# Two masked attention layers, quantised feed-forward and loss-routed expert adapters

A Trainium2 kernel in raw Bass, and a series of changes to it. Each change is traced through the code, then its result is given.

The kernel runs 8 iterations, each over IB = 8 blocks of 128 rows in two chunks of four, with one `Fori` loop per engine. The tensor engine transposes, projects, scores and mixes in the PSUM tiles `S`, `T`, `V` and `O`. The scalar engine copies, exponentiates and writes the high parts of `packed`. The vector engine takes statistics, normalises, writes the low parts and masks, while gpsimd computes `rstd`, subtracts row maxima and gathers expert weights, and sync loads inputs and copies `packed` into `qst` and `kst`. Each `Signal` is primed with its count per iteration, so `done` waits for an index of this iteration and `past` for one of the previous; `claim` makes the tensor engine wait for the last recorded reader of a PSUM tile before it writes the tile again.

## The inputs

The reference program's inputs, by name, type and shape:

~~~text
x: float32 [64, 128, 256]
ctx_1024: float32 [64, 128, 256]
_lenS2: int32 [64]
mask_Bx1xSxS2_if1: int32 [64, 1, 128, 128]
L0_xattn_w_q: float32 [256, 256]
L0_xattn_b_q: float32 [256]
L0_xattn_w_k: float32 [256, 256]
L0_xattn_b_k: float32 [256]
L0_xattn_w_v: float32 [256, 256]
L0_xattn_b_v: float32 [256]
L0_xattn_w_o: float32 [256, 256]
L0_xattn_b_o: float32 [256]
L0_ffn_W1: float32 [1024, 256]
L0_ffn_b1: float32 [1024]
L0_ffn_W2: float32 [256, 1024]
L0_ffn_b2: float32 [256]
L1_xattn_W_q: float32 [256, 256]
L1_xattn_W_k: float32 [256, 256]
L1_xattn_W_v: float32 [256, 256]
L1_xattn_W_o: float32 [256, 256]
L1_ffn_W_base: float32 [256, 256]
L1_ffn_b_base: float32 [256]
L1_ffn_Wd1: float32 [8, 256, 64]
L1_ffn_bd1: float32 [8, 64]
L1_ffn_Wd2: float32 [8, 64, 256]
L1_ffn_bd2: float32 [8, 256]
L1_ffn_Wa_down: float32 [8, 256, 64]
L1_ffn_ba_down: float32 [8, 64]
L1_ffn_Wa_up: float32 [8, 64, 256]
L1_ffn_ba_up: float32 [8, 256]
~~~

## The kernel

This version passes the check below. Parts that the changes do not touch are left out, as marked.

~~~python
from contextlib import ExitStack
import numpy as np
import concourse.bass as bass
from concourse import mybir
F32 = mybir.dt.float32
F16 = mybir.dt.float16
BF16 = mybir.dt.bfloat16
I32 = mybir.dt.int32
U32 = mybir.dt.uint32
ALU = mybir.AluOpType
ACT = mybir.ActivationFunctionType
AX = mybir.AxisListType
RADD = bass.bass_isa.ReduceOp.add
P = 128
B = 64
D = 256
KD = D // P
H = 16
HD = D // H
F = 1024
KF = F // P
E = 8
R = 64
CB = 4
NC = 2
IB = CB * NC
ITERS = B // IB
CT = CB * P
UNITS = 2 * IB
UH = H // 2
PAIRS = H // 2
LAG = 3
EPS = 1e-5
HUGE = 3e38
ROUND = 1.5 * 2.0 ** 23
SCALE = 0.25
FILL = (-4e9, -4e6)
def carry(eng, tally):
    eng.sem_inc(tally, 1)
def part_index(l, c, j, m):
    return ((2 * l + 1 - j) * NC + c) * KD + m
class Signal:
    def __init__(self, sem, per):
        self.sem, self.per = sem, per
    def prime(self, eng):
        eng.sem_inc(self.sem, self.per)
    def done(self, eng, it, n):
        eng.wait_ge(self.sem, it * self.per + (self.per + n + 1))
    def past(self, eng, it, n):
        eng.wait_ge(self.sem, it * self.per + (n + 1))
    def slot(self, eng, it, n, slots):
        if n >= slots:
            self.done(eng, it, n - slots)
        else:
            self.past(eng, it, self.per + n - slots)
def build(nc, x, ctx_in, lens, mask, wq0, bq0, wk0, bk0, wv0, bv0, wo0, bo0, w1t, b1, w2t, b2,
          wq1, wk1, wv1, wo1, w_base, b_base, wd1, bd1, wd2, bd2, wa_down, ba_down, wa_up, ba_up,
          out):
    with ExitStack() as ctx:
        def sb(name, shape, dt):
            return ctx.enter_context(nc.sbuf_tensor(name, shape, dt))
        def pb(name, shape):
            return ctx.enter_context(nc.psum_tensor(name, shape, F32))
        def sem(name):
            return ctx.enter_context(nc.semaphore(name))
# ... lines 66 to 127 left out
        S = [pb(f"psS{k}", [P, 1024]) for k in range(2)]
        T = [pb(f"psT{k}", [P, 512]) for k in range(2)]
        V = pb("psV", [P, 512])
        O = pb("psO", [P, 512])
        def signal(name, per):
            return Signal(sem(name), per)
# ... lines 134 to 150 left out
        xT_copied = signal("xT_copied", 4 * NC)
        qk_high = signal("qk_high", 2 * NC * 2 * KD)
        exp_done = signal("exp_done", 2 * UNITS)
        probsT_copied = signal("probsT_copied", 4 * UNITS)
# ... lines 155 to 162 left out
        normed = signal("normed", 4 * IB)
        qk_low = signal("qk_low", 2 * NC * 2 * KD)
        v_copied = signal("v_copied", 2 * IB)
        masked = signal("masked", 2 * UNITS)
# ... lines 167 to 182 left out
        shifted = signal("shifted", 2 * UNITS)
        STACK = 16 * (4 * 4 + 8 * 4)
        GATHER = 16 * 4 * CB
        x_loaded, ctx_loaded, mask_loaded = sem("x_loaded"), sem("ctx_loaded"), sem("mask_loaded")
        stacked = [sem(f"stacked{c}") for c in range(NC)]
        gathered = sem("gathered")
        stored = [sem(f"stored{c}") for c in range(NC)]
        w_loaded, ffn_w_loaded = sem("w_loaded"), sem("ffn_w_loaded")
        wd2_loaded = sem("wd2_loaded")
        consts_set, consts_ready = sem("consts_set"), sem("consts_ready")
        zeros_set, gamma_part, gamma_sum = sem("zeros_set"), sem("gamma_part"), sem("gamma_sum")
        quant, staged_free = sem("quant"), sem("staged_free")
        dve_tally, pool_tally = sem("dve_tally"), sem("pool_tally")
        xv = x.rearrange("b s d -> s b d")
        cv = ctx_in.rearrange("b s d -> s b d")
        mv_dram = mask.rearrange("b o q k -> q (b o) k")
        outv = out.rearrange("b s d -> s b d")
        def rows(w):
            return w.rearrange("(k p) n -> p k n", p=P)
        def col(b):
            return b.rearrange("(k p) -> p k", p=P)
        def everywhere(b):
            return b.rearrange("(a n) -> a n", a=1).to_broadcast([P, D])
        WEIGHTS = [(ctx_w[:], rows(src)) for ctx_w, src in (
            (wk[0], wk0), (wv[0], wv0), (wq[0], wq0), (wo[0], wo0), (wk[1], wk1), (wv[1], wv1),
# ... lines 208 to 217 left out
        N_W = len(WEIGHTS)
        N_ZEROS = 3
        block = ctx.enter_context(nc.Block())
        @block.sync
        def _(sp):
            n_ffn = 0
            for dst, src in ((w1_ld.rearrange("p (k f) -> p k f", k=KD), w1t.rearrange("(k p) f -> p k f", p=P)),
                             (w2_ld.rearrange("p (k d) -> p k d", k=KF), w2t.rearrange("(k p) d -> p k d", p=P))):
                sp.dma_start(dst, src).then_inc(ffn_w_loaded, 16)
                n_ffn += 1
            sp.wait_ge(zeros_set, N_ZEROS)
            with nc.allow_non_contiguous_dma(reason="biases, one or a few for each partition, once"):
                for dst, src in WEIGHTS:
                    sp.dma_start(dst, src).then_inc(w_loaded, 16)
            with sp.Fori(0, ITERS) as it:
                probsT_ready.past(sp, it, 4 * UNITS - 1)
                sp.dma_start(ctx_ld, cv[:, bass.ds(it * IB, IB), :]).then_inc(ctx_loaded, 16)
                sp.dma_start(x_ld, xv[:, bass.ds(it * IB, IB), :]).then_inc(x_loaded, 16)
                mixed_ready.past(sp, it, 2 * IB - 1)
                sp.dma_start(mask_ld, mv_dram[:, bass.ds(it * IB, IB), :]).then_inc(mask_loaded, 16)
                for l in range(2):
                    for c in range(NC):
                        if l == 0:
                            scores_ready.past(sp, it, UNITS + 8 * c + 7)
                        else:
                            scores_ready.done(sp, it, 8 * c + 7)
                            ffn_ready.done(sp, it, 0)
                        for j, dst in ((1, kst), (0, qst)):
                            qk_high.done(sp, it, part_index(l, c, j, KD - 1))
                            qk_low.done(sp, it, part_index(l, c, j, KD - 1))
                            hi, lo = packed[:, c, j, 0], packed[:, c, j, 1]
                            for quad in range(4):
                                src = (hi, hi, lo, lo)[quad] if j == 0 else (hi, lo, hi, lo)[quad]
                                if j == 0:
                                    for r in range(4):
                                        sp.dma_start(qst[32 * quad:32 * quad + 32, c, r:PAIRS:4, :],
                                                     src[32 * r:32 * r + 32]).then_inc(stacked[c], 16)
                                else:
                                    for r in range(8):
                                        s = r % 2
                                        sp.dma_start(
                                            kst[32 * quad + 16 * s:32 * quad + 16 * s + 16, c, r // 2:PAIRS:4, s, :],
                                            src[16 * r:16 * r + 16]).then_inc(stacked[c], 16)
            sp.wait_ge(stored[0], 16 * (ITERS + 1))
            sp.wait_ge(stored[1], 16 * (ITERS + 1))
        @block.gpsimd
        def _(pool):
            for s in (veps_ready, rstd_ready, bias_added, shifted):
                s.prime(pool)
            nc.gpsimd.memset(ident[:], 0.0).then_inc(consts_set, 1)
            nc.gpsimd.memset(sel[:], 0.0).then_inc(consts_set, 1)
            nc.gpsimd.memset(ones[:], 1.0).then_inc(consts_ready, 1)
            nc.gpsimd.memset(mhalf[:], -0.5).then_inc(consts_ready, 1)
            nc.gpsimd.iota(kpos[:], pattern=[[1, P]], base=0, channel_multiplier=0,
                           allow_small_or_imprecise_dtypes=True).then_inc(consts_ready, 1)
            pool.wait_ge(consts_set, 2)
            nc.gpsimd.affine_select(out=ident[:], in_=ident[:], compare_op=ALU.not_equal, fill=1.0,
                                    base=0, pattern=[[-1, P]], channel_multiplier=1).then_inc(consts_ready, 1)
            nc.gpsimd.memset(sel[:, 0, 0:HD], 1.0).then_inc(consts_ready, 1)
            nc.gpsimd.memset(sel[:, 1, HD:2 * HD], 1.0).then_inc(consts_ready, 1)
            for w in range(2):
                pool.wait_ge(gamma_part, w + 1)
                nc.gpsimd.partition_all_reduce(gam[:, 2 + w:3 + w], gam[:, w:w + 1], P, RADD).then_inc(gamma_sum, 1)
            pool.wait_ge(w_loaded, 16 * N_W)
            pool.wait_ge(consts_ready, 7)
            def rstd_of(it, s, c):
                moments.done(pool, it, (s * NC + c) * CB + CB - 1)
                if s:
                    normed.done(pool, it, ((s - 1) * NC + c) * CB + CB - 1)
                else:
                    normed.past(pool, it, (3 * NC + c) * CB + CB - 1)
                b0 = c * CB
                carry(pool, pool_tally)
                nc.gpsimd.tensor_scalar(veps[:, b0:b0 + CB], mv[:, b0:b0 + CB, 1], EPS, None, ALU.add)\
                    .then_inc(veps_ready.sem, 1)
                veps_ready.done(pool, it, s * NC + c)
                nc.gpsimd.tensor_tensor(rstd[:, b0:b0 + CB], veps[:, b0:b0 + CB], mhalf[:, 0:CB], ALU.pow)\
                    .then_inc(rstd_ready.sem, 1)
            with pool.Fori(0, ITERS) as it:
                pool.wait_ge(x_loaded, it * 16 + 16)
                for c in range(NC):
                    pool.wait_ge(stored[c], it * 16 + 16)
                    nc.gpsimd.tensor_tensor(xr[:, c * CB:c * CB + CB, :], x_ld[:, c * CB:c * CB + CB, :],
                                            bob[:].unsqueeze(1).to_broadcast([P, CB, D]), ALU.add)\
                        .then_inc(bias_added.sem, 1)
                    rstd_of(it, 0, c)
                for l in range(2):
                    for u in range(UNITS):
                        g = UNITS * l + u
                        max_done.done(pool, it, g)
                        nc.gpsimd.tensor_tensor(sm[:, g % 4], sm[:, g % 4],
                                                mx[:, g % 4].unsqueeze(2).to_broadcast([P, UH, P]),
                                                ALU.subtract).then_inc(shifted.sem, 1)
                    for c in range(NC):
                        rstd_of(it, 2 * l + 1, c)
                    if l == 0:
                        for c in range(NC):
                            normed.done(pool, it, (NC + c) * CB + CB - 1)
                            blk = xr[:, c * CB:c * CB + CB, :]
                            nc.gpsimd.tensor_tensor(blk, blk, b2b[:].unsqueeze(1).to_broadcast([P, CB, D]),
                                                    ALU.add).then_inc(bias_added.sem, 1)
                        for c in range(NC):
                            rstd_of(it, 2, c)
                for c in range(NC):
                    for b in range(CB):
                        expert_found.done(pool, it, c * CB + b)
                        if b == 0:
                            if c:
                                up_ready.done(pool, it, c - 1)
                            else:
                                up_ready.past(pool, it, NC - 1)
                        carry(pool, pool_tally)
                        e = pool.value_load(lidx[0:1, c * CB + b, 0:1], min_val=0, max_val=E - 1)
                        pool.dma_start(dws[:, b], wa_down[bass.ds(e, 1)].rearrange("a (k p) r -> p (a k) r", p=P))\
                            .then_inc(gathered, 16)
                        with nc.allow_non_contiguous_dma(reason="64 biases, one for each partition"):
                            pool.dma_start(das[:, b:b + 1], ba_down[bass.ds(e, 1)].rearrange("a r -> r a"))\
                                .then_inc(gathered, 16)
                        pool.dma_start(ups[0:R, b, :], wa_up[bass.ds(e, 1)].rearrange("a r d -> (a r) d"))\
                            .then_inc(gathered, 16)
                        pool.dma_start(ups[R:R + 1, b, :], ba_up[bass.ds(e, 1)]).then_inc(gathered, 16)
                pool.nop()
        @block.scalar
        def _(act):
            for s in (ctxT_copied, xT_copied, qk_high, exp_done, probsT_copied, h_relu, hd_relu,
                      squared, a_relu):
                s.prime(act)
            for c in range(NC):
                act.sem_inc(stored[c], 16)
                act.sem_inc(stacked[c], 16)
            act.wait_ge(w_loaded, 16 * N_W)
            def store(it, c):
                y_ready.done(act, it, c)
                act.dma_start(outv[:, bass.ds(it * IB + c * CB, CB), :],
                              xr[:, c * CB:c * CB + CB, :]).then_inc(stored[c], 16)
            def copy_xT(it, s, c):
# ... lines 354 to 358 left out
                elif s == 2:
                    h_ready.done(act, it, 4 * c + 3)
                else:
                    q_ready.done(act, it, NC + c)
                if s == 1:
                    nc.scalar.activation(xs16[c][:, 0].rearrange("p k t -> p (k t)"), S[0][:], ACT.Copy)\
                        .then_inc(xT_copied.sem, 1)
                else:
                    nc.scalar.activation(xT[c][:].rearrange("p k t -> p (k t)"), S[0][:], ACT.Copy)\
                        .then_inc(xT_copied.sem, 1)
            def high_parts(it, l, c, j):
                (k_ready if j else q_ready).done(act, it, 2 * l + c)
                if j:
                    act.wait_ge(stacked[c], (it * 2 + l) * STACK + 16)
                    if l:
                        ffn_ready.done(act, it, 1)
                    else:
                        recon_ready.past(act, it, NC * E - 1)
                src = S[0] if j else S[1]
                for m in range(KD):
                    nc.scalar.activation(packed[:, c, j, 0, m], src[:, m * CT:m * CT + CT], ACT.Identity,
                                         bias=bqk[:, l, j, m:m + 1]).then_inc(qk_high.sem, 1)
            def attention(it, l):
                for t in range(UNITS + LAG):
                    if 2 <= t < UNITS + 2:
                        g = UNITS * l + t - 2
                        shifted.done(act, it, g)
                        nc.scalar.activation(sm[:, g % 4], sm[:, g % 4], ACT.Exp, scale=SCALE)\
                            .then_inc(exp_done.sem, 1)
                    if t >= LAG:
                        u = t - LAG
                        g = UNITS * l + u
                        if g >= 2:
                            mixed_ready.done(act, it, g // 2 - 1)
                        else:
                            mixed_ready.past(act, it, 2 * IB - 1)
                            bound_ready.done(act, it, 0)
                        for q in range(2):
                            probsT_ready.done(act, it, 2 * g + q)
                            nc.scalar.activation(pT[:, u % 2, 4 * q:4 * q + 4].rearrange("p h t -> p (h t)"),
                                                 T[q][:], ACT.Copy).then_inc(probsT_copied.sem, 1)
# ... lines 400 to 454 left out
        def _(dve):
            for s in (bound_part, bound_ready, stats_done, moments, normed, qk_low, v_copied, masked,
                      max_done, recip_done, attT_ready, att_added, x_low, h_high, h_low, ffn_added,
                      diffed, loss_out, best_loss, expert_found, y_ready):
# ... lines 459 to 461 left out
            nc.vector.memset(v2[:], 0.0).then_inc(quant, 1)
            nc.vector.memset(aT[R:R + 2, :], 1.0).then_inc(consts_ready, 1)
            dve.wait_ge(ffn_w_loaded, 32)
            n = 1
            for w, ld in enumerate((w1_ld, w2_ld)):
                nc.vector.tensor_reduce(gam[:, w:w + 1], ld, AX.X, ALU.add, apply_absolute_value=True)\
                    .then_inc(gamma_part, 1)
            for w, (ld, dst) in enumerate(((w1_ld, w1q), (w2_ld, w2q))):
# ... lines 470 to 490 left out
            dve.wait_ge(quant, n + 2)
            dve.wait_ge(consts_ready, 7)
            def statistics(it, s, b):
                n = s * IB + b
                c = b // CB
                if s == 0:
                    src = x_ld
                    dve.wait_ge(x_loaded, it * 16 + 16)
                else:
                    src = xr
                    if s == 2:
                        ffn_added.done(dve, it, c)
                    else:
                        att_added.done(dve, it, IB * (s // 2) + b)
                moments.slot(dve, it, n, IB)
                nc.vector.bn_stats(stats[:, b], src[:, b, :]).then_inc(stats_done.sem, 1)
            def aggregate(it, s, b):
                n = s * IB + b
                stats_done.done(dve, it, n)
                normed.slot(dve, it, n, IB)
                carry(dve, dve_tally)
                nc.vector.bn_aggr(mv[:, b], stats[:, b]).then_inc(moments.sem, 1)
            def normalise(it, s, c):
                rstd_ready.done(dve, it, s * NC + c)
                xT_ready.slot(dve, it, s * NC + c, NC)
                for b in range(CB):
                    src = (x_ld if s == 0 else xr)[:, c * CB + b, :]
                    k = c * CB + b
                    nc.vector.tensor_scalar(xn[c][:, b], src, mv[:, k, 0:1], rstd[:, k:k + 1], ALU.subtract,
                                            ALU.mult).then_inc(normed.sem, 1)
            def low_parts(it, l, c, j):
                src = S[0] if j else S[1]
                for m in range(KD):
                    qk_high.done(dve, it, part_index(l, c, j, m))
                    nc.vector.scalar_tensor_tensor(out=packed[:, c, j, 1, m], in0=src[:, m * CT:m * CT + CT],
                                                   scalar=bqk[:, l, j, m:m + 1], in1=packed[:, c, j, 0, m],
                                                   op0=ALU.add, op1=ALU.subtract).then_inc(qk_low.sem, 1)
            def values(it, l, c):
                v_ready.done(dve, it, 2 * l + c)
                mixed_ready.slot(dve, it, l * IB + c * CB + CB - 1, IB)
                for b in range(CB):
                    nc.vector.tensor_tensor(v2[:, c, b, :, 0:4:3, :],
                                            S[1][:, b * D:b * D + D].rearrange("p (a s d) -> p a s d", a=PAIRS, s=2),
                                            bvb[:, l].rearrange("p (a s d) -> p a s d", a=PAIRS, s=2),
                                            ALU.add).then_inc(v_copied.sem, 1)
            def attention(it, l):
                for t in range(UNITS + 9):
                    b1_, b2_, b3_ = t - 6, t - 8, t - 9
                    if t < UNITS:
                        g = UNITS * l + t
                        scores_ready.done(dve, it, g)
                        if g >= 4:
                            probsT_ready.done(dve, it, 2 * (g - 4) + 1)
                        elif g < 2:
                            ctxT_ready.done(dve, it, NC - 1)
                        else:
                            bias_added.done(dve, it, NC - 1)
                            normed.done(dve, it, IB - 1)
                        nc.vector.tensor_tensor(sm[:, g % 4], S[t % 2][:].rearrange("p (h t) -> p h t", t=P),
                                                bound[:, l, t // 2].unsqueeze(1).to_broadcast([P, UH, P]),
                                                ALU.min).then_inc(masked.sem, 1)
                    if b1_ >= 0 and b1_ % 2 == 0 and b1_ // 2 < IB:
                        g = l * IB + b1_ // 2
                        mixed_ready.done(dve, it, g)
                        attT_ready.slot(dve, it, g, 2)
                        nc.vector.reciprocal(rden[:, g % 2], V[:, 2 * P:4 * P]).then_inc(recip_done.sem, 1)
                    if 1 <= t <= UNITS:
                        g = UNITS * l + t - 1
                        masked.done(dve, it, g)
                        shifted.slot(dve, it, g, 4)
                        nc.vector.reduce_max(mx[:, g % 4], sm[:, g % 4], AX.X).then_inc(max_done.sem, 1)
                    if b1_ >= 0 and b1_ % 2 == 0 and b1_ // 2 < IB:
                        g = l * IB + b1_ // 2
                        recip_done.done(dve, it, g)
                        oproj_ready.slot(dve, it, g, 2)
                        nc.vector.tensor_tensor(attT[:, g % 2], V[:, 0:2 * P], rden[:, g % 2], ALU.mult)\
                            .then_inc(attT_ready.sem, 1)
                    if b2_ >= 0 and b2_ % 2 == 0 and b2_ // 2 < IB:
                        b = b2_ // 2
                        g = l * IB + b
                        oproj_ready.done(dve, it, g)
                        if l == 0:
                            bias_added.done(dve, it, b // CB)
                        nc.vector.tensor_tensor(xr[:, b], O[:, 0:D], xr[:, b], ALU.add).then_inc(att_added.sem, 1)
                    if b3_ >= 0 and b3_ % 2 == 0 and b3_ // 2 < IB:
                        statistics(it, 2 * l + 1, b3_ // 2)
                    if t - 10 >= 0 and t % 2 == 0 and (t - 10) // 2 < IB:
                        aggregate(it, 2 * l + 1, (t - 10) // 2)
                    if t == 19:
                        normalise(it, 2 * l + 1, 0)
                normalise(it, 2 * l + 1, 1)
            with dve.Fori(0, ITERS) as it:
                for b in range(IB):
                    statistics(it, 0, b)
                for b in range(IB):
                    aggregate(it, 0, b)
                scores_ready.past(dve, it, 2 * UNITS - 1)
                masked.past(dve, it, 2 * UNITS - 1)
                dve.wait_ge(mask_loaded, it * 16 + 16)
                nc.vector.tensor_scalar(bound[:, 0], mask_ld, 0.0, HUGE, ALU.not_equal, ALU.mult)\
                    .then_inc(bound_part.sem, 1)
                for b in range(IB):
                    ins = nc.vector.tensor_scalar(bound[:, 1, b], kpos[:], lens_f[:, bass.ds(it * IB + b, 1)], HUGE, ALU.is_lt,
# ... lines 594 to 601 left out
                for l in range(2):
# ... lines 603 to 611 left out
                    if l == 0:
                        for c in range(NC):
# ... lines 614 to 617 left out
                            if c == 0:
                                scores_ready.done(dve, it, UNITS - 1)
                            else:
                                for k in range(NC):
                                    dve.wait_ge(stacked[k], (it * 2 + 1) * STACK + 16)
# ... lines 623 to 630 left out
                        for c in range(NC):
# ... lines 632 to 634 left out
                            nc.vector.tensor_tensor(blk, S[1][:], blk, ALU.add).then_inc(ffn_added.sem, 1)
                            for b in range(CB):
                                statistics(it, 2, c * CB + b)
                            for b in range(CB):
                                aggregate(it, 2, c * CB + b)
                def choose(c):
                    loss_ready.done(dve, it, c)
                    k = c * CB * E
                    best_loss.past(dve, it, NC * CB - 1)
                    nc.vector.tensor_scalar(lneg[:, k:k + CB * E], V[0:1, 0:CB * E], -1.0, None, ALU.mult)\
                        .then_inc(loss_out.sem, 1)
                    loss_out.done(dve, it, c)
                    carry(dve, dve_tally)
                    for b in range(CB):
                        nc.vector.max(lmax[:, c * CB + b], lneg[:, k + b * E:k + b * E + E])\
                            .then_inc(best_loss.sem, 1)
                    for b in range(CB):
                        best_loss.done(dve, it, c * CB + b)
                        carry(dve, dve_tally)
                        nc.vector.max_index(lidx[:, c * CB + b], lmax[:, c * CB + b],
                                            lneg[:, k + b * E:k + b * E + E]).then_inc(expert_found.sem, 1)
                for c in range(NC):
                    xT_copied.done(dve, it, 3 * NC + c)
                    for e in range(E):
                        n = E * c + e
                        recon_ready.done(dve, it, n)
                        if n >= 2:
                            squared.done(dve, it, CB * (n - 1) - 1)
                        else:
                            h_low.done(dve, it, KF - 1)
                        for k in range(KD):
# ... lines 666 to 677 left out
        def _(pe):
# ... lines 679 to 682 left out
            pe.wait_ge(w_loaded, 16 * N_W)
            pe.wait_ge(consts_ready, 7)
            pe.wait_ge(quant, 13)
            reader = {"S0": (y_ready, 0), "S1": (y_ready, 1), "T0": (a_relu, CB - 1), "T1": (a_relu, 2 * CB - 1),
                      "V": (loss_out, 1), "O": (att_added, 2 * IB - 1)}
            first = dict(reader)
            seen = set()
            def claim(it, tile, signal_, n):
                sig, m = reader[tile]
                if tile in seen:
                    sig.done(pe, it, m)
                else:
                    sig.past(pe, it, m)
                seen.add(tile)
                reader[tile] = (signal_, n)
            def flip(it, dst, src, last):
                for k in range(KD):
                    for b in range(CB):
                        ins = nc.tensor.transpose(dst[:, k * CT + b * P:k * CT + b * P + P],
                                                  src[:, b, k * P:k * P + P], ident[:])
                ins.then_inc(last.sem, 1)
            def transpose_x(it, s, c):
                claim(it, "S0", *((x_low, c) if s == 1 else (xT_copied, s * NC + c)))
                normed.done(pe, it, s * IB + c * CB + CB - 1)
                flip(it, S[0], xn[c], xT_ready)
            def project(dst, w, src, last):
                for m in range(KD):
                    for k in range(KD):
                        ins = nc.tensor.matmul(dst[:, m * CT:m * CT + CT], w[:, k, m * P:m * P + P], src[:, k],
                                               start=(k == 0), stop=(k == KD - 1))
                ins.then_inc(last.sem, 1)
            def attention(it, l):
                def scores(u):
                    g = UNITS * l + u
                    b, c = u // 2, u // 8
                    claim(it, f"S{u % 2}", masked, g)
                    if u % 8 == 0:
                        pe.wait_ge(stacked[c], (it * 2 + l + 1) * STACK + 16)
                    t0 = (b % CB) * P
                    for a in range(4):
                        pair = 4 * (u % 2) + a
                        ins = nc.tensor.matmul(
                            S[u % 2][:, a * 2 * P:a * 2 * P + 2 * P], qst[:, c, pair, t0:t0 + P],
                            kst[:, c, pair, :, t0:t0 + P], start=True, stop=True)
                    ins.then_inc(scores_ready.sem, 1)
                def transposes(u):
                    g = UNITS * l + u
                    exp_done.done(pe, it, g)
                    for q in range(2):
                        claim(it, f"T{q}", probsT_copied, 2 * g + q)
                        for h in range(4):
                            ins = nc.tensor.transpose(T[q][:, h * P:h * P + P], sm[:, g % 4, 4 * q + h], ident[:])
                        ins.then_inc(probsT_ready.sem, 1)
                def mix(u):
                    g = UNITS * l + u
                    b, half = u // 2, u % 2
                    c = b // CB
                    if half == 0:
                        claim(it, "V", attT_ready, l * IB + b)
                        v_copied.done(pe, it, l * IB + b)
                    probsT_copied.done(pe, it, 2 * g + 1)
                    for part in range(2):
                        for s in range(2):
                            for a in range(4):
                                pair = 4 * half + a
                                w = v2[:, c, b % CB, pair, 2 * s:2 * s + 2] if part == 0 else sel[:, s]
                                if part == 0:
                                    w = w.rearrange("p s d -> p (s d)")
                                ins = nc.tensor.matmul(
                                    V[32 * a:32 * a + 32, (2 * part + half) * P:(2 * part + half) * P + P], w,
                                    pT[:, half, 2 * a + s], start=(s == 0), stop=(s == 1))
                    if half:
                        ins.then_inc(mixed_ready.sem, 1)
                def output(b):
                    g = l * IB + b
                    claim(it, "O", att_added, g)
                    attT_ready.done(pe, it, g)
                    for k in range(KD):
                        ins = nc.tensor.matmul(O[:, 0:D], attT[:, g % 2, k * P:k * P + P], wo[l][:, k],
                                               start=(k == 0), stop=(k == KD - 1))
                    ins.then_inc(oproj_ready.sem, 1)
                for t in range(UNITS + LAG + 4):
                    if t < UNITS:
                        scores(t)
                    if LAG <= t < UNITS + LAG:
                        transposes(t - LAG)
                    if LAG + 1 <= t < UNITS + LAG + 1:
                        mix(t - LAG - 1)
                    if t >= 7 and t % 2 == 1 and (t - 7) // 2 < IB:
                        output((t - 7) // 2)
            with pe.Fori(0, ITERS) as it:
                pe.wait_ge(ctx_loaded, it * 16 + 16)
                for c in range(NC):
                    claim(it, f"S{c}", ctxT_copied, c)
                    flip(it, S[c], ctx_ld[:, c * CB:c * CB + CB], ctxT_ready)
                for l in range(2):
                    for c in range(NC):
                        if l == 0:
                            ctxT_copied.done(pe, it, c)
                        claim(it, "S0", qk_low, part_index(l, c, 1, KD - 1))
                        project(S[0], wk[l], ctxT[:, c], k_ready)
                        claim(it, "S1", v_copied, l * IB + c * CB + CB - 1)
                        for b in range(CB):
                            for k in range(KD):
                                ins = nc.tensor.matmul(S[1][:, b * D:b * D + D], ctxT[:, c, k, b * P:b * P + P],
                                                       wv[l][:, k], start=(k == 0), stop=(k == KD - 1))
                        ins.then_inc(v_ready.sem, 1)
                    for c in range(NC):
                        transpose_x(it, 2 * l, c)
                        claim(it, "S1", qk_low, part_index(l, c, 0, KD - 1))
                        xT_copied.done(pe, it, 2 * l * NC + c)
                        project(S[1], wq[l], xT[c], q_ready)
                    attention(it, l)
                    if l == 0:
                        for c in range(NC):
                            transpose_x(it, 1, c)
                            x_low.done(pe, it, c)
                            for j in range(KF // 2):
                                claim(it, f"S{(j + 1) % 2}", h_relu, KF * c + 2 * j + 1)
                                for m in range(2):
                                    f0 = (2 * j + m) * P
                                    for n in range(2 * KD):
# ... lines 805 to 809 left out
                        for c in range(NC):
                            claim(it, "S1", ffn_added, c)
                            h_low.done(pe, it, 4 * c + 3)
                            for b in range(CB):
# ... lines 814 to 818 left out
                for c in range(NC):
                    transpose_x(it, 3, c)
                    xT_copied.done(pe, it, 3 * NC + c)
                    for j in range(2):
                        claim(it, f"S{(j + 1) % 2}", hd_relu, 4 * c + 2 * j + 1)
                        for m in range(2):
                            e0 = 2 * (2 * j + m)
# ... lines 826 to 830 left out
                    for e in range(E):
                        claim(it, f"S{(e + 1) % 2}", diffed, (E * c + e) * KD + 1)
                        hd_relu.done(pe, it, 4 * c + e // 2)
                        for m in range(KD):
                            ins = nc.tensor.matmul(S[(e + 1) % 2][:, m * CT:m * CT + CT],
                                                   wd2s[:, e, m * P:m * P + P], hd[c][:, e // 2],
                                                   start=True, stop=True)
                        ins.then_inc(recon_ready.sem, 1)
                    claim(it, "V", loss_out, c)
                    squared.done(pe, it, CB * E * (c + 1) - 1)
                    nc.tensor.matmul(V[0:1, 0:CB * E], ones[:], acc[:, CB * E * c:CB * E * c + CB * E],
                                     start=True, stop=True).then_inc(loss_ready.sem, 1)
                for c in range(NC):
                    pe.wait_ge(gathered, (it * NC + c + 1) * GATHER)
                    claim(it, f"T{c}", a_relu, c * CB + CB - 1)
                    for b in range(CB):
                        for k in range(KD):
                            ins = nc.tensor.matmul(T[c][0:R, b * P:b * P + P], dws[:, b, k], xT[c][:, k, b * P:b * P + P],
                                                   start=(k == 0), stop=(k == KD - 1))
                    ins.then_inc(down_ready.sem, 1)
                    claim(it, f"S{c}", y_ready, c)
                    for b in range(CB):
                        for k in range(KD):
                            nc.tensor.matmul(S[c][:, b * D:b * D + D], xT[c][:, k, b * P:b * P + P], wb[:, k],
                                             start=(k == 0), stop=False)
                        a_relu.done(pe, it, c * CB + b)
                        ins = nc.tensor.matmul(S[c][:, b * D:b * D + D], aT[:, b * P:b * P + P], ups[:, b],
                                               start=False, stop=True)
                    ins.then_inc(up_ready.sem, 1)
            assert reader == first, reader
_ARGS = [
# ... lines 862 to 870 left out
_TRANSPOSED = {"w1t", "w2t", "wq1", "wk1", "wv1", "wo1"}
def kernel(**inputs):
    import concourse.bacc as bacc
    from concourse.bass_utils import run_bass_kernel_spmd
    nc = bacc.Bacc("TRN2", target_bir_lowering=False, num_devices=1)
    arrays, args = {}, []
    for name, key in _ARGS:
        a = np.asarray(inputs[key])
        a = np.ascontiguousarray(a.T if name in _TRANSPOSED else a)
        arrays[f"in_{name}"] = a
        args.append(nc.dram_tensor(f"in_{name}", a.shape, mybir.dt.from_np(a.dtype), kind="ExternalInput").ap())
    y = nc.dram_tensor("out_y", (B, P, D), F32, kind="ExternalOutput").ap()
    nc.disable_value_cache = True
    build(nc, *args, y)
    r = run_bass_kernel_spmd(nc, [arrays], core_ids=[0])
    return r.results[0]["out_y"]
~~~

## The check

Each version is built for the chip and then run in the instruction-level simulator with its race detector on. The run must end, and the outputs must be finite and agree with the reference within bounds. A version can fail by a data race (a PSUM bank conflict among them), a semaphore race, a deadlock, NaN or inf, wrong values, a read of memory that it has not written, or a refusal by the build. The simulator fills memory that was never written with NaN and refuses most reads of bytes that still belong to an earlier tile.

## Change 1, to the kernel above

~~~diff
--- before.py
+++ after.py
@@ -192,7 +192,6 @@
         consts_set, consts_ready = sem("consts_set"), sem("consts_ready")
         zeros_set, gamma_part, gamma_sum = sem("zeros_set"), sem("gamma_part"), sem("gamma_sum")
         quant, staged_free = sem("quant"), sem("staged_free")
-        dve_tally, pool_tally = sem("dve_tally"), sem("pool_tally")
         xv = x.rearrange("b s d -> s b d")
         cv = ctx_in.rearrange("b s d -> s b d")
         mv_dram = mask.rearrange("b o q k -> q (b o) k")
@@ -287,7 +286,6 @@
                 else:
                     normed.past(pool, it, (3 * NC + c) * CB + CB - 1)
                 b0 = c * CB
-                carry(pool, pool_tally)
                 nc.gpsimd.tensor_scalar(veps[:, b0:b0 + CB], mv[:, b0:b0 + CB, 1], EPS, None, ALU.add)\
                     .then_inc(veps_ready.sem, 1)
                 veps_ready.done(pool, it, s * NC + c)
@@ -326,7 +324,6 @@
                                 up_ready.done(pool, it, c - 1)
                             else:
                                 up_ready.past(pool, it, NC - 1)
-                        carry(pool, pool_tally)
                         e = pool.value_load(lidx[0:1, c * CB + b, 0:1], min_val=0, max_val=E - 1)
                         pool.dma_start(dws[:, b], wa_down[bass.ds(e, 1)].rearrange("a (k p) r -> p (a k) r", p=P))\
                             .then_inc(gathered, 16)
@@ -508,7 +505,6 @@
                 n = s * IB + b
                 stats_done.done(dve, it, n)
                 normed.slot(dve, it, n, IB)
-                carry(dve, dve_tally)
                 nc.vector.bn_aggr(mv[:, b], stats[:, b]).then_inc(moments.sem, 1)
             def normalise(it, s, c):
                 rstd_ready.done(dve, it, s * NC + c)
@@ -644,13 +640,11 @@
                     nc.vector.tensor_scalar(lneg[:, k:k + CB * E], V[0:1, 0:CB * E], -1.0, None, ALU.mult)\
                         .then_inc(loss_out.sem, 1)
                     loss_out.done(dve, it, c)
-                    carry(dve, dve_tally)
                     for b in range(CB):
                         nc.vector.max(lmax[:, c * CB + b], lneg[:, k + b * E:k + b * E + E])\
                             .then_inc(best_loss.sem, 1)
                     for b in range(CB):
                         best_loss.done(dve, it, c * CB + b)
-                        carry(dve, dve_tally)
                         nc.vector.max_index(lidx[:, c * CB + b], lmax[:, c * CB + b],
                                             lneg[:, k + b * E:k + b * E + E]).then_inc(expert_found.sem, 1)
                 for c in range(NC):
~~~

The change deletes the semaphores dve_tally and pool_tally and every carry call that incremented them on the vector and gpsimd engines, leaving the carry function defined. Two things are to be checked: whether bn_aggr in aggregate is held by both stats_done and normed without the increment between, and whether value_load reads lidx only after expert_found reports that max_index has written it.

`bn_stats` writes `stats[:, b]` and adds 1 to `stats_done`. `aggregate` then calls `stats_done.done(dve, it, n)` and `normed.slot(dve, it, n, IB)`, and both waits stand in the vector engine's own stream in front of `bn_aggr`. For n >= 8 the second names index n - 8 of `normed`, the `normalise` that read `mv[:, b]` one stage earlier; for n < 8 it names index 24 + n of the previous iteration. `normalise` waits for `rstd_ready`, so the gpsimd read of `mv` has ended too. The deleted increment fed a semaphore that no printed line waits on, so both waits still hold `bn_aggr`.

`max_index` writes `lidx[:, c * CB + b]` and adds 1 to `expert_found` when it completes. `expert_found.done(pool, it, c * CB + b)` names the same index and precedes `value_load`. At b = 0 an `up_ready` wait lies between them, which only delays the load.

The other removed calls leave their waits in place: `moments` and `normed` before `veps`, `loss_out` before `max`, `best_loss` before `max_index`.

Verdict: it passes the check.

Result: the version passed the check.

## Change 2, on top of change 1

~~~diff
--- before.py
+++ after.py
@@ -192,6 +192,7 @@
         consts_set, consts_ready = sem("consts_set"), sem("consts_ready")
         zeros_set, gamma_part, gamma_sum = sem("zeros_set"), sem("gamma_part"), sem("gamma_sum")
         quant, staged_free = sem("quant"), sem("staged_free")
+        dve_tally, pool_tally = sem("dve_tally"), sem("pool_tally")
         xv = x.rearrange("b s d -> s b d")
         cv = ctx_in.rearrange("b s d -> s b d")
         mv_dram = mask.rearrange("b o q k -> q (b o) k")
@@ -242,8 +243,8 @@
                             scores_ready.done(sp, it, 8 * c + 7)
                             ffn_ready.done(sp, it, 0)
                         for j, dst in ((1, kst), (0, qst)):
-                            qk_high.done(sp, it, part_index(l, c, j, KD - 1))
-                            qk_low.done(sp, it, part_index(l, c, j, KD - 1))
+                            qk_high.done(sp, it, ((2 * l + c) * 2 + j) * KD + 1)
+                            qk_low.done(sp, it, ((2 * l + c) * 2 + j) * KD + 1)
                             hi, lo = packed[:, c, j, 0], packed[:, c, j, 1]
                             for quad in range(4):
                                 src = (hi, hi, lo, lo)[quad] if j == 0 else (hi, lo, hi, lo)[quad]
@@ -269,6 +270,7 @@
             nc.gpsimd.memset(mhalf[:], -0.5).then_inc(consts_ready, 1)
             nc.gpsimd.iota(kpos[:], pattern=[[1, P]], base=0, channel_multiplier=0,
                            allow_small_or_imprecise_dtypes=True).then_inc(consts_ready, 1)
+            nc.gpsimd.memset(aT[R:R + 2, :], 1.0).then_inc(consts_ready, 1)
             pool.wait_ge(consts_set, 2)
             nc.gpsimd.affine_select(out=ident[:], in_=ident[:], compare_op=ALU.not_equal, fill=1.0,
                                     base=0, pattern=[[-1, P]], channel_multiplier=1).then_inc(consts_ready, 1)
@@ -505,6 +507,7 @@
                 n = s * IB + b
                 stats_done.done(dve, it, n)
                 normed.slot(dve, it, n, IB)
+                carry(dve, dve_tally)
                 nc.vector.bn_aggr(mv[:, b], stats[:, b]).then_inc(moments.sem, 1)
             def normalise(it, s, c):
                 rstd_ready.done(dve, it, s * NC + c)
@@ -640,6 +643,7 @@
                     nc.vector.tensor_scalar(lneg[:, k:k + CB * E], V[0:1, 0:CB * E], -1.0, None, ALU.mult)\
                         .then_inc(loss_out.sem, 1)
                     loss_out.done(dve, it, c)
+                    carry(dve, dve_tally)
                     for b in range(CB):
                         nc.vector.max(lmax[:, c * CB + b], lneg[:, k + b * E:k + b * E + E])\
                             .then_inc(best_loss.sem, 1)
@@ -773,7 +777,7 @@
                     for c in range(NC):
                         if l == 0:
                             ctxT_copied.done(pe, it, c)
-                        claim(it, "S0", qk_low, part_index(l, c, 1, KD - 1))
+                        claim(it, "S0", qk_low, ((2 * l + c) * 2 + 1) * KD + 1)
                         project(S[0], wk[l], ctxT[:, c], k_ready)
                         claim(it, "S1", v_copied, l * IB + c * CB + CB - 1)
                         for b in range(CB):
~~~

The change restores dve_tally, pool_tally and two vector carry calls, renumbers the sync engine's qk_high and qk_low waits and the "S0" claim, and adds a gpsimd memset of aT. Two things are to be checked: whether the renumbered counts follow the order in which parts of packed are produced, and whether consts_ready at 7 covers every setup write, both memsets of aT[R:R + 2] being ordered.

The tensor engine projects the keys of both chunks before either query, and each part adds KD = 2 to its semaphore. In layer 0 the keys hold indices 0 to 3 of `qk_low` and the queries 4 to 7. The new "S0" claim records 3 for key chunk 0, so key chunk 1 would wait for its own low parts. That fault stands inside the `Fori` loops, behind `consts_ready` and `w_loaded`.

`consts_ready` now gets seven increments from gpsimd and one from the vector engine, eight against waits for 7. The vector memset of the same `aT` rows is unordered too, but it stands behind a memset of 4096 elements per partition in `v2`.

Nearer lies the `iota` in front of the new memset; `pool.wait_ge(consts_set, 2)` comes after both. The Trainium skill, in GPSIMD Engine Reference, states that a Q7 core starts the next Pool instruction once its own share is done. It gives core k partitions 16k to 16k + 15 of every instruction. Counted from each instruction's own first partition, core 4 writes partitions 64-79 of `kpos`, and core 0 serves the memset that begins at partition 64. Both cores can be writing within those 16 partitions at once, during setup.

Verdict: it fails with a data race.

Result: the version failed with a data race.

~~~text
RaceCondition: Serialization hazard (Pool instruction with Q7 core 4 writing SBUF partitions 64-79 then Pool instruction with Q7 core 0 writing SBUF partitions 64-79): the earlier instruction is Pool instruction #10 and engine Pool is only synchronized with Pool instructions through #4 when the current instruction issues; two Q7 cores both reading, or both writing, the same 16 SBUF partitions at the same time can corrupt data and hang the Pool engine (seen on trn2 hardware). Make the Pool engine wait for the earlier instruction's completion before it issues the current one.
Earlier instruction:
I-434 :  PL Iota out=[dt.float32@kpos_set:[[128, 128], [1, 128]]] pattern=[[1, 128]] base=0 channel_multiplier=0  update:S[consts_ready]++1
Current instruction:
[cut]
~~~

## Change 3, on top of change 1

~~~diff
--- before.py
+++ after.py
@@ -35,8 +35,6 @@
 ROUND = 1.5 * 2.0 ** 23
 SCALE = 0.25
 FILL = (-4e9, -4e6)
-def carry(eng, tally):
-    eng.sem_inc(tally, 1)
 def part_index(l, c, j, m):
     return ((2 * l + 1 - j) * NC + c) * KD + m
 class Signal:
@@ -574,6 +572,7 @@
                         aggregate(it, 2 * l + 1, (t - 10) // 2)
                     if t == 19:
                         normalise(it, 2 * l + 1, 0)
+                aggregate(it, 2 * l + 1, IB - 1)
                 normalise(it, 2 * l + 1, 1)
             with dve.Fori(0, ITERS) as it:
                 for b in range(IB):
@@ -874,7 +873,6 @@
         arrays[f"in_{name}"] = a
         args.append(nc.dram_tensor(f"in_{name}", a.shape, mybir.dt.from_np(a.dtype), kind="ExternalInput").ap())
     y = nc.dram_tensor("out_y", (B, P, D), F32, kind="ExternalOutput").ap()
-    nc.disable_value_cache = True
     build(nc, *args, y)
     r = run_bass_kernel_spmd(nc, [arrays], core_ids=[0])
     return r.results[0]["out_y"]
~~~

The change deletes the carry function, adds a call of aggregate for block IB - 1 after the loop in the vector engine's attention, and drops the disable_value_cache setting. Two things are to be checked: whether moments receives exactly the 4 * IB increments per iteration that its waits assume, and whether e from value_load and values computed from it are current at every use.

UNITS is 16, so the loop in `attention` runs t = 0 to 24, and its `aggregate` call runs at even t from 10 to 24, for blocks 0 to 7. Block IB - 1 = 7 is therefore served at t = 24, and the added call repeats it directly behind. In layer 0 both calls have n = 15 and wait for `stats_done` index 15 and `normed` index 7. Neither waits on `moments`, the only semaphore that the first `bn_aggr` increments. Two vector instructions write `mv[:, 7]` and nothing reports the first complete before the second issues.

The two writes carry equal values, so that pair alone breaks only the check's rule. The count is a second fault, met later: each call of `attention` adds 9, making 34 against 32, and `rstd_of(it, 2, 0)`, waiting for 20 increments, passes at 8 + 9 + 3, one block short.

Each `value_load` binds its own `e` for the four transfers behind it, and `it` changes only at the back edge, with its expressions computed inside the body. Those values are current, and the race on `mv` stands.

Verdict: it fails with a data race.

Result: the version failed with a data race.

~~~text
RaceCondition: Single-core race (core 0)
WRITE(mv) without proper synchronization with prior op WRITE(mv) which is DVE instruction #146, but this WRITE is only synchronized with DVE instructions through #145.
Prior Instruction I-2115 : DVE BNStatsAggregate wait:S[normed]>=R[DVE_tmp_1701] out=[dt.float32@mv_set+14:[[16, 128], [1, 2]]] in=[dt.float32@stats_set+42:[[48, 128], [1, 6]]]  update:S[moments]++1
Current Instruction I-2118 : DVE BNStatsAggregate wait:S[normed]>=R[DVE_tmp_1701] out=[dt.float32@mv_set+14:[[16, 128], [1, 2]]] in=[dt.float32@stats_set+42:[[48, 128], [1, 6]]]  update:S[moments]++1
~~~

## Change 4, to the kernel above

~~~diff
--- before.py
+++ after.py
@@ -508,7 +508,6 @@
                 n = s * IB + b
                 stats_done.done(dve, it, n)
                 normed.slot(dve, it, n, IB)
-                carry(dve, dve_tally)
                 nc.vector.bn_aggr(mv[:, b], stats[:, b]).then_inc(moments.sem, 1)
             def normalise(it, s, c):
                 rstd_ready.done(dve, it, s * NC + c)
@@ -521,7 +520,7 @@
             def low_parts(it, l, c, j):
                 src = S[0] if j else S[1]
                 for m in range(KD):
-                    qk_high.done(dve, it, part_index(l, c, j, m))
+                    qk_high.done(dve, it, ((2 * l + c) * 2 + (0 if j == 0 else 1)) * KD + m)
                     nc.vector.scalar_tensor_tensor(out=packed[:, c, j, 1, m], in0=src[:, m * CT:m * CT + CT],
                                                    scalar=bqk[:, l, j, m:m + 1], in1=packed[:, c, j, 0, m],
                                                    op0=ALU.add, op1=ALU.subtract).then_inc(qk_low.sem, 1)
@@ -789,7 +788,7 @@
                         ins.then_inc(v_ready.sem, 1)
                     for c in range(NC):
                         transpose_x(it, 2 * l, c)
-                        claim(it, "S1", qk_low, part_index(l, c, 0, KD - 1))
+                        claim(it, "S1", qk_low, (2 * l + c) * 2 * KD + 1)
                         xT_copied.done(pe, it, 2 * l * NC + c)
                         project(S[1], wq[l], xT[c], q_ready)
                     attention(it, l)
@@ -880,7 +879,6 @@
         arrays[f"in_{name}"] = a
         args.append(nc.dram_tensor(f"in_{name}", a.shape, mybir.dt.from_np(a.dtype), kind="ExternalInput").ap())
     y = nc.dram_tensor("out_y", (B, P, D), F32, kind="ExternalOutput").ap()
-    nc.disable_value_cache = True
     build(nc, *args, y)
     r = run_bass_kernel_spmd(nc, [arrays], core_ids=[0])
     return r.results[0]["out_y"]
~~~

The change removes the carry call from aggregate, renumbers the qk_high wait in low_parts and the qk_low entry of the "S1" claim, and drops disable_value_cache. Two things are to be checked: whether low_parts waits for the qk_high increment of the packed slice it subtracts, and whether the "S1" claim records the qk_low increment of the last low_parts read of S[1] for that chunk.

The tensor engine projects both key chunks into `S[0]` before any query. `high_parts` adds 2 to `qk_high` for each part, so in the first iteration, primed at 16, key chunk 0 brings it to 18. `low_parts(it, 0, 0, 1)` now waits with m = 0 for index (0 * 2 + 1) * 2 = 2, a count of 19. That is the first high part of key chunk 1, not of the slice it subtracts.

That increment needs `k_ready` index 1, from `project` for key chunk 1. The projection stands behind `claim(it, "S0", ...)`, whose recorded reader is `qk_low` index 1, a count of 18. `qk_low` is still 16, because the vector engine has not written a single low part. The vector engine waits for the scalar engine, the scalar engine for the tensor engine, and the tensor engine for the vector engine.

The "S1" claim is wrong as well: it records index 1 for query chunk 0, whose low parts are indices 4 and 5, so `S[1]` would be overwritten too soon. The circle closes before any query is projected, so that fault is never reached.

Verdict: it deadlocks.

Result: the version deadlocked.

~~~text
DeadlockException: Deadlock detected!
simulate(): machine quiescent with 23 timeline(s) still parked — deadlock:
  Core 0: DVE waits for ACT, ACT waits for PE, PE waits for DVE.
  The program has branches, so an instruction said to be still to come may never run.
  Core 0: DVE is stuck at I-1795 (TensorScalarPtr, kernel.py:524): qk_high (Sem118) is 18 and must be >= 19. ACT I-876 (Activation, kernel.py:379) adds 1 on each pass of its loop, and ACT is stuck in that loop at I-882; 15 more instructions would add to it.
  Core 0: ACT is stuck at I-882 (EventSemaphore, just before kernel.py:379): k_ready (Sem103) is 5 and must be >= 6. PE I-2767 (Matmult, kernel.py:710) adds 1 on each pass of its loop, and PE is stuck in that loop at I-2783; 3 more instructions would add to it.
  Core 0: PE is stuck at I-2783 (Matmult, kernel.py:710): qk_
~~~

## Change 5, on top of change 1

~~~diff
--- before.py
+++ after.py
@@ -35,8 +35,6 @@
 ROUND = 1.5 * 2.0 ** 23
 SCALE = 0.25
 FILL = (-4e9, -4e6)
-def carry(eng, tally):
-    eng.sem_inc(tally, 1)
 def part_index(l, c, j, m):
     return ((2 * l + 1 - j) * NC + c) * KD + m
 class Signal:
@@ -874,7 +872,6 @@
         arrays[f"in_{name}"] = a
         args.append(nc.dram_tensor(f"in_{name}", a.shape, mybir.dt.from_np(a.dtype), kind="ExternalInput").ap())
     y = nc.dram_tensor("out_y", (B, P, D), F32, kind="ExternalOutput").ap()
-    nc.disable_value_cache = True
     build(nc, *args, y)
     r = run_bass_kernel_spmd(nc, [arrays], core_ids=[0])
     return r.results[0]["out_y"]
~~~

The change deletes the carry function, which has no callers in the version it starts from, and drops the line that sets nc.disable_value_cache. Two things are to be checked: whether each value_load of lidx gives its own e to the four dma_start calls after it, and whether every wait count and slice computed from it takes the value of the current pass.

`expert_found.done(pool, it, c * CB + b)` precedes each `e = pool.value_load(...)`. The two Python loops unroll into eight loads per pass, each from its own element of `lidx`. The four `dma_start` calls that use `bass.ds(e, 1)` stand between one load and the next. A cached value goes stale when the kernel rewrites the register beneath it. No printed line does that: `e` arrives from `value_load` as a value, is rebound at each load, and no register is written by hand. Each block's transfers use that block's expert.

The other runtime value is `it`, one loop variable for each engine's `Fori`, which changes only at the back edge. Counts such as `it * self.per + (self.per + n + 1)` and slices such as `bass.ds(it * IB, IB)` are written inside the body, so the operations that compute them run again on every pass. Reusing a result within one pass gives the same number: for `normed`, with 32 per iteration, index n means 32 * it + 33 + n wherever `done` names it. The waits behind the sync loop use the constant `16 * (ITERS + 1)`.

Verdict: it passes the check.

Result: the version passed the check.

## Change 6, on top of change 5

~~~diff
--- before.py
+++ after.py
@@ -781,7 +781,7 @@
                         ins.then_inc(v_ready.sem, 1)
                     for c in range(NC):
                         transpose_x(it, 2 * l, c)
-                        claim(it, "S1", qk_low, part_index(l, c, 0, KD - 1))
+                        claim(it, "S1", qk_low, (2 * l + c) * 2 * KD + 1)
                         xT_copied.done(pe, it, 2 * l * NC + c)
                         project(S[1], wq[l], xT[c], q_ready)
                     attention(it, l)
~~~

The change replaces part_index in the "S1" claim before the query projection with (2 * l + c) * 2 * KD + 1. Two things are to be checked: whether the qk_low count recorded for chunk 0 is reached only after low_parts has read S[1], before chunk 1 is projected there, and whether the count recorded for chunk 1 protects S[1] likewise before scores writes it.

`low_parts(it, 0, 0, 0)` reads query chunk 0 from `S[1]`. Both key chunks precede the queries, so in layer 0 the keys hold `qk_low` indices 0 to 3, query chunk 0 holds 4 and 5, and query chunk 1 holds 6 and 7. The claim for chunk 0 now records index 1, the last low part of key chunk 0. The claim for chunk 1 waits for that, a count of 18 in the first iteration, reached before query chunk 0 is even projected. The other waits on the way are `normed`, added by `normalise`, and `xT_copied`, for copies of `S[0]`; `low_parts` adds to neither.

So the projection of chunk 1 can write `S[1][:, 0:512]` while the vector engine reads those columns for m = 0. The Trainium skill, in PSUM — Partial Sum Buffer, states that two engines in one bank and quadrant at once collide and nothing arbitrates.

For chunk 1 the count recorded is index 5 where its last low part is 7. `scores(1)` claims `S[1]` on that index, and `stacked[0]` covers only chunk 0, so this read is exposed too, later than the first.

Verdict: it fails with a data race.

Result: the version failed with a data race.

~~~text
PsumBankConflict: PSUM bank conflict (core 0): PE WRITE(psS1) and the earlier DVE READ(psS1) both use PSUM bank 2, partitions 0-31, and nothing orders them: the earlier instruction is DVE instruction #67 and engine PE is only synchronized with DVE instructions through #66. Two engines may not access one 2048-byte PSUM bank within the same 32-partition quadrant at the same time, reads included and whether or not their bytes overlap (here partitions 0-127 on DVE and 0-127 on PE): the bank is one single-ported RAM per partition and the hardware does not arbitrate. On trn2 the NEFF runs to completion and NRT reports TRAINIUM_NC_ERROR_TYPE_PSUM_COLLISION (NRT_EXEC_COMPLETED_WITH_ERR, code 1004), a colliding read can return corrupted data and a colliding Activation or DVE write is mostly dropped; measured for every pairing of a PE write, an Activation read or write and a DVE read or write in one block, clean across quadrants and across banks. Order the two with a semaphore wait, or put them on different banks. (neuron-cc's scheduler fences such pairs, in a pass concourse does not run; Tile serializes the accesses to each PSUM bank.)
[cut]
~~~

## Change 7, to the kernel above

~~~diff
--- before.py
+++ after.py
@@ -508,7 +508,6 @@
                 n = s * IB + b
                 stats_done.done(dve, it, n)
                 normed.slot(dve, it, n, IB)
-                carry(dve, dve_tally)
                 nc.vector.bn_aggr(mv[:, b], stats[:, b]).then_inc(moments.sem, 1)
             def normalise(it, s, c):
                 rstd_ready.done(dve, it, s * NC + c)
@@ -880,7 +879,6 @@
         arrays[f"in_{name}"] = a
         args.append(nc.dram_tensor(f"in_{name}", a.shape, mybir.dt.from_np(a.dtype), kind="ExternalInput").ap())
     y = nc.dram_tensor("out_y", (B, P, D), F32, kind="ExternalOutput").ap()
-    nc.disable_value_cache = True
     build(nc, *args, y)
     r = run_bass_kernel_spmd(nc, [arrays], core_ids=[0])
     return r.results[0]["out_y"]
~~~

The change removes the carry call before bn_aggr in aggregate and drops the line that sets nc.disable_value_cache. Two things are to be checked: whether bn_aggr is held by both the stats_done wait and the normed wait that precede it, and whether e from value_load and every count or slice computed from it are current at each use.

`aggregate` keeps two waits in front of `bn_aggr`. `stats_done.done(dve, it, n)` reports the `bn_stats` that wrote `stats[:, b]`; the Trainium skill, in VectorE: DVE Perf Modes, states that the drain between two instructions does not make a read after a write on this engine safe, and that a semaphore does. `normed.slot(dve, it, n, IB)` names the `normalise` that last read `mv[:, b]`: index n - 8 when n >= 8, otherwise index 24 + n of the previous iteration. Both stand in one in-order stream before the instruction. The removed `carry` only added to `dve_tally`, which no printed line waits on, so it ordered nothing.

Each of the eight `value_load` calls in a pass follows its own `expert_found` wait and binds a fresh `e`, used by the four transfers before the next load. Nothing printed rewrites a register under a value, which is what would make a cached one stale. `it` changes only at the back edge of each `Fori`. Expressions of it, such as `it * self.per + (n + 1)` or `bass.ds(it * IB + b, 1)`, are computed inside the body on every pass, so a result reused within the pass is the number needed.

Verdict: it passes the check.

Result: the version passed the check.

## Change 8, on top of change 5

~~~diff
--- before.py
+++ after.py
@@ -240,8 +240,8 @@
                             scores_ready.done(sp, it, 8 * c + 7)
                             ffn_ready.done(sp, it, 0)
                         for j, dst in ((1, kst), (0, qst)):
-                            qk_high.done(sp, it, part_index(l, c, j, KD - 1))
-                            qk_low.done(sp, it, part_index(l, c, j, KD - 1))
+                            qk_high.done(sp, it, ((2 * l + c) * 2 + j) * KD + 1)
+                            qk_low.done(sp, it, ((2 * l + c) * 2 + j) * KD + 1)
                             hi, lo = packed[:, c, j, 0], packed[:, c, j, 1]
                             for quad in range(4):
                                 src = (hi, hi, lo, lo)[quad] if j == 0 else (hi, lo, hi, lo)[quad]
~~~

The change replaces part_index in the sync engine's qk_high and qk_low waits with ((2 * l + c) * 2 + j) * KD + 1. Two things are to be checked: whether the waits before the qst copies of each chunk cover both query parts of packed for that chunk, and whether the counts awaited before the kst copies cover the key parts and depend on nothing those copies release.

In layer 0 the scalar and vector engines produce the keys of chunks 0 and 1 as indices 0 to 3 of `qk_high` and `qk_low`, because the tensor engine projects both before any query. Query chunk 0 holds indices 4 and 5, query chunk 1 holds 6 and 7. For c = 0 the sync engine takes j = 1 first and waits for index 3, then j = 0 and waits for index (0 * 2 + 0) * 2 + 1 = 1, already passed.

So the copies into `qst` for chunk 0 issue once the key parts are done, at a count of 20 in the first iteration. The scalar engine writes `packed[:, 0, 0, 0]` at counts 21 and 22, and nothing holds the transfers for it. They read `packed` unordered against that write. For c = 1 the earlier wait for index 7 covers the query parts.

Before `kst`, chunk 0 waits for index 3 and chunk 1 for 7, past their own key parts at 1 and 3. Of the `stacked` counts, key chunk 1 waits only for `stacked[1]` increments from earlier copies, and the queries wait for no `stacked` count, so no circle forms there. The read of unfinished query parts remains.

Verdict: it fails with a data race.

Result: the version failed with a data race.

~~~text
RaceCondition: Single-core race (core 0)
READ(packed) without proper synchronization with prior op WRITE(packed) which is Activation instruction #8, but this READ is only synchronized with Activation instructions through #6. The current op is SDMA packets on HWDGE queue of SP (qSPDynamicHW) engines 0,1,2,3,4,5,6,7,8,9,10,11,12,13,14,15 (#64 on engine 0).
Prior Instruction I-879 : ACT Activation wait:S[q_ready]>=R[Activation_tmp_847] out=[dt.float16@packed_set:[[8192, 128], [1, 512]]] in=[dt.float32@psS1_set:[[1024, 128], [1, 512]], dt.float32@bqk_set:[[8, 128], [1, 1]], 1, 0] func=ActivationFunctionType.Identity  update:S[qk_high]++1
[cut]
~~~
